# A change to a kernel

A Trainium2 kernel in raw Bass. Each change is traced through the code before it is run; then its result is given, and at the end why.

## The inputs

From the reference program:

~~~python
kernel_name = 'mk_seq_postln_d2_jaxref_r4_7f6b8a'
~~~

The reference program's inputs, by name, type and shape:

~~~text
L0_attn_x: float32 [2, 1024, 512]
L0_attn_wq: float32 [512, 512]
L0_attn_wk: float32 [512, 512]
L0_attn_wv: float32 [512, 512]
L0_attn_wo: float32 [512, 512]
L0_attn_lambda_q1: float32 [16]
L0_attn_lambda_k1: float32 [16]
L0_attn_lambda_q2: float32 [16]
L0_attn_lambda_k2: float32 [16]
L0_attn_subln_w: float32 [32]
L0_ffn_gate_w: int32 [2048, 512]
L0_ffn_gate_scale: float32 [2048]
L0_ffn_up_w: int32 [2048, 512]
L0_ffn_up_scale: float32 [2048]
L0_ffn_down_w: int32 [512, 2048]
L0_ffn_down_scale: float32 [512]
L1_attn_Wq: float32 [512, 512]
L1_attn_Wk: float32 [128, 512]
L1_attn_Wv: float32 [128, 512]
L1_attn_Wo: float32 [512, 512]
L1_attn_lambda_q1: float32 [16]
L1_attn_lambda_k1: float32 [16]
L1_attn_lambda_q2: float32 [16]
L1_attn_lambda_k2: float32 [16]
L1_attn_ln_w: float32 [32]
L1_ffn_weight: float32 [512, 512]
L1_ffn_scale_weight: float32 [512]
L1_ffn_bias: float32 [512]
~~~

## The kernel

This version passes the check below. Parts that the changes do not touch are left out, as marked.

~~~python
import math
from contextlib import ExitStack
import concourse.bass as bass
from concourse import mybir
F32 = mybir.dt.float32
BF16 = mybir.dt.bfloat16
I32 = mybir.dt.int32
F32R = mybir.dt.float32r
ALU = mybir.AluOpType
ACT = mybir.ActivationFunctionType
AX = mybir.AxisListType
ds = bass.ds
P = 128
B, T, D = 2, 1024, 512
TOK = B * T
KD = D // P
CH = 512
NCH = TOK // CH
NT = TOK // P
HD = 16
VD = 2 * HD
NH = D // VD
KV_HEADS = 4
PARTS = 2
# ... lines 25 to 28 left out
SROWS = len(Q_PART) * HD
FROWS = SROWS + 2
HALF = P // 2
STACK_LOADS = 2 * (len(Q_PART) + len(K_PART))
KT = T // P
QC = T // CH
QPC = CH // P
HEADS = B * NH
SBUF_ALIGN = 32
GT = 2
GROUPS = FT // GT
GROUP_BUFFERS = 2
H_SIZE = GROUP_BUFFERS * GT * CH
WRITTEN_OUT = 6
GW = KD * GT * P
EPS = 1e-5
LAMBDA_INIT = 0.8 - 0.6 * math.exp(-0.3 * 12)
# ... lines 46 to 56 stand in the diff
class Layer:
    def __init__(self, name, k_dims, v_dims, causal, pattern, first_pairs, copied_after):
        self.name, self.k_dims, self.v_dims, self.causal = name, k_dims, v_dims, causal
        self.k_heads = 2 if k_dims == D else 1
        self.q_tiles, self.k_tiles = D // P, k_dims // P
        self.units = NCH * (self.q_tiles + self.k_tiles)
        tiles = list(range(self.q_tiles + self.k_tiles))
        early = [0, self.q_tiles] + [m for m in tiles if m not in (0, self.q_tiles)]
        self.tile = [(c, m) for c in range(NCH) for m in (early if c else tiles)]
        self.steps = [(qc, kt, max(0, kt - QPC * qc) * P if causal else 0)
                      for qc in range(QC) for kt in range(QPC * (qc + 1) if causal else KT)]
        self.pairs = []
        for qt in range(KT):
            keys = (qt + 1) * P if causal else T
            for kc in range(-(-keys // CH)):
                self.pairs.append((qt, kc, min(CH, keys - kc * CH), causal and kc == qt // QPC))
        self.masking = [u for u, x in enumerate(self.pairs) if x[3]]
        self.qc_last = [max(s for s, x in enumerate(self.steps) if x[0] == qc) for qc in range(QC)]
        self.pattern, self.first_pairs, self.copied_after = pattern, first_pairs, copied_after
        self.items = self.projections() + self.heads()
        later = [x[1] for x in self.items[self.items.index(("shift", 0)):] if x[0] == "unit"]
        self.shift_store = later[1] if len(later) > 1 else None
        self.filled_at, self.bank_at = {}, {}
        bank = fills = 0
        for item in self.items:
            if item[0] == "pair":
                self.bank_at["maxima", *item[1:], 0], self.bank_at["maxima", *item[1:], 1] = bank, bank + 1
                fills += 1
                self.filled_at["maxima", *item[1:], 0] = self.filled_at["maxima", *item[1:], 1] = fills
                bank += 2
            elif item[0] in ("maxima", "shift", "turn"):
                fills += 1
                self.bank_at[item], self.filled_at[item] = bank, fills
                bank += 1
    def projections(self):
        MT = self.q_tiles + self.k_tiles
# ... lines 93 to 100 stand in the diff
            out.append(item)
            if shift_at == i:
                out.append(("shift", 0))
            while i >= start and at * (len(work) - start) < self.first_pairs * (i + 1 - start):
                out.append(("pair", *divmod(at, len(self.pairs))))
                at += 1
                if at == len(self.pairs):
                    shift_at = i + 1
        return out
    def heads(self):
        S, U = len(self.steps), len(self.pairs)
        done = {"score": [SUM_LAG] * 2, "maxima": [self.first_pairs] * 2, "sum": 0, "shift": 1}
        out, turns = [("score", *divmod(i, S), sub) for i in range(SUM_LAG) for sub in range(2)], []
        def take(name, size, sub):
            at = done[name][sub]
            done[name][sub] += 1
            if at < HEADS * size:
                out.append((name, *divmod(at, size), sub))
        for _ in range(HEADS):
            for what in self.pattern:
                if what in "SUV":
                    for _ in range(2 if what == "S" else 1):
                        take("score", S, 0 if done["score"][0] == done["score"][1] else 1)
                elif what in "PQR":
                    for sub in {"P": (0, 1), "Q": (0,), "R": (1,)}[what]:
                        take("maxima", U, sub)
                elif what == "X" and done["shift"] < HEADS:
                    out.append(("shift", done["shift"]))
                    done["shift"] += 1
                elif what == "T" and turns:
                    out.append(("turn", *turns.pop(0)))
                elif what == "W":
                    n, s = divmod(done["sum"], S)
                    out.append(("sum", n, s))
                    done["sum"] += 1
                    if s in self.qc_last:
                        turns.append((n, self.qc_last.index(s)))
        return out + [("turn", *t) for t in turns]
    def masked_before(self, n, u):
        at = self.masking.index(u)
        return (n, self.masking[at - 1]) if at else (n - 1, self.masking[-1])
    def v_column(self, n):
        tile = (n // NH) * KT
        col = (n % NH) * VD if self.v_dims == D else ((n % NH) // (NH // KV_HEADS)) * VD
# ... lines 145 to 154 stand in the diff
        self.offset = -(-nc.sbuf_base // SBUF_ALIGN) * SBUF_ALIGN
        self.whole = ctx.enter_context(nc.sbuf_tensor(name, [P, size], F32))
    def taken_by(self, user, shape, dtype, at=0):
        return self.nc.alloc_sbuf_tensor_at(f"{self.name}_{user}", shape, dtype, offset=self.offset + 4 * at)
class Split:
    def __init__(self, hi, lo):
        self.hi, self.lo = hi, lo
    def __getitem__(self, at):
        return Split(self.hi[at], self.lo[at])
def product(pe, out, terms, start=True, stop=True):
    passes = [x for lhs, rhs in terms for x in ((lhs.hi, rhs.hi), (lhs.hi, rhs.lo), (lhs.lo, rhs.hi))]
    for i, (lhs, rhs) in enumerate(passes):
        last = pe.matmul(out, lhs, rhs, start=start and i == 0, stop=stop and i == len(passes) - 1)
    return last
def wait_from_first(engine, semaphore, count):
    if not isinstance(count, int) or count > 0:
        engine.wait_ge(semaphore, count)
def attention_phase(nc, L, xT, q_parts_d, k_parts_d, v_sb, attn_area, w_first, neg_lambda, C, early_q, early_k, loads, w_d=None,
                    x_stage=None, xT_d=None):
    S, U, KH, MT = len(L.steps), len(L.pairs), L.k_heads, L.q_tiles + L.k_tiles
    PAIRS = HEADS // 2
    widths = [D, L.k_dims, L.v_dims]
    first_load = xT_d is not None
    attn = attn_area.whole
    with ExitStack() as ctx:
        sb = lambda n, s, d: ctx.enter_context(nc.sbuf_tensor(f"{L.name}_{n}", s, d))
        ps = lambda n, s, d: ctx.enter_context(nc.psum_tensor(f"{L.name}_{n}", s, d))
        sem = lambda n: ctx.enter_context(nc.semaphore(f"{L.name}_{n}"))
        w_at = [KD * sum(widths[:i]) for i in range(3)]
        staged = [attn_area.whole[:, w_first + at:w_first + at + KD * x].rearrange("p (k n) -> p k n", k=KD)
                  for at, x in zip(w_at, widths)]
        w_area = Area(ctx, nc, f"{L.name}_w_hi", max(KD * sum(widths), PRING * 2 * CH + CH + 2 * QPC * VD))
        w = [Split(w_area.taken_by(f"w{n}", [P, KD, x], F32R, at),
                   attn_area.taken_by(f"{L.name}_w{n}_lo", [P, KD, x], F32R, w_first + at))
             for n, at, x in zip("qkv", w_at, widths)]
        part = [[sb(f"part{r}{i}", [P, CH], F32R) for i in range(PARTS)] for r in range(PART_BUFFERS)]
        q = [early_q] + [xT.hi[:, 2 * (i % 2):2 * (i % 2) + 2, (i // 2) * T:(i // 2 + 1) * T] for i in range(PAIR_RING)]
        k = [early_k] + [xT.lo[:, 2 * (i % 2):2 * (i % 2) + KH, (i // 2) * T:(i // 2 + 1) * T] for i in range(PAIR_RING)]
        prob = [w_area.taken_by(f"prob{i}", [P, 2, CH], F32, i * 2 * CH) for i in range(PRING)]
        sums = w_area.taken_by("sums", [P, CH], F32, PRING * 2 * CH)
        half = w_area.taken_by("half", [P, QPC, 2, VD], F32, PRING * 2 * CH + CH)
        ones_rows = attn_area.taken_by(f"{L.name}_ones_rows", [2, T], F32R, NT * D - T)
        ones = sb("ones", [P, VD], F32)
        maxima = sb("maxima", [P, 2, 2 * KT, 2], F32)
        shift = sb("shift", [P, 2 * KT], F32)
        shift_rows = [sb(f"shift_rows{i}", [2 * KT, P], F32R) for i in range(2)]
        if L.causal:
# ... lines 202 to 209 stand in the diff
            w_in, x_in = [None, sem("w_in1"), sem("w_in2")], [None] + [sem(f"x_in{c}") for c in range(1, NCH)]
            pool_hi, pool_lo = sem("pool_hi"), sem("pool_lo")
        split_hi, split_lo = sem("split_hi"), sem("split_lo")
        qk_done, v_done, v_kept = sem("qk_done"), sem("v_done"), sem("v_kept")
        part_hi, part_lo = sem("part_hi"), sem("part_lo")
        stored = [sem(f"stored{r}") for r in range(PART_BUFFERS)]
        q_in = [sem(f"q_in{i}") for i in range(PAIR_RING + 1)]
        shift_in = sem("shift_in")
        ready = sem("ready")
        scored, exped, masked, summed, out_copied = (sem("scored"), sem("exped"), sem("masked"), sem("summed"),
                                                     sem("out_copied"))
        filled, freed = sem("filled"), sem("freed")
        shift_made, shift_copied = sem("shift_made"), sem("shift_copied")
        out_recip, out_kept = sem("out_recip"), sem("out_kept")
        loaded = sem("loaded")
        block = ctx.enter_context(nc.Block())
        jobs = [(staged[0][:, i, :], w[0][:, i, :], None) for i in range(KD)]
        if first_load:
            jobs += [(x_stage[:, i, 0:CH], xT[:, i, 0:CH], None) for i in range(KD)]
# ... lines 229 to 231 left out
        def slot(p):
            return 1 + (p - 1) % PAIR_RING if p else 0
# ... lines 234 to 236 left out
        def diagonal(s):
            qc, kt, _ = L.steps[s]
            return L.causal and kt >= QPC * qc
        def selected(n, s):
            return n * sum(diagonal(i) for i in range(S)) + sum(diagonal(i) for i in range(s + 1))
        @block.sync
        def _(sp):
            def load(p):
                i = slot(p)
# ... lines 246 to 248 left out
                elif p > PAIR_RING:
                    sp.wait_ge(scored, (p - PAIR_RING + 1) * 4 * S)
                else:
                    wait_stored(QC * MT)
                    sp.wait_ge(v_done, NT // B * ((i - 1) // 2 + 1))
                for sub in range(2):
                    for at in range(len(Q_PART)):
                        rows = slice(HALF * sub + at * HD, HALF * sub + (at + 1) * HD)
                        kept = slice(Q_PART[at] * HD, (Q_PART[at] + 1) * HD)
                        first = 4 * p + sub
                        sp.dma_start(q[i][rows, :, :].bitcast(F32), q_parts_d[first:first + 3:2, kept, :].rearrange("s r t -> r s t")
# ... lines 260 to 262 left out
                        sp.dma_start(k[i][rows, :, :].bitcast(F32), k_parts_d[heads, kept, :].rearrange("s r t -> r s t")
                                     ).then_inc(q_in[i], 16)
                    if p <= PAIR_RING:
                        for h in range(KH):
                            sp.dma_start(k[i][HALF * sub + SROWS:HALF * sub + FROWS, h, :].bitcast(F32),
                                         ones_rows[:, :].bitcast(F32)).then_inc(q_in[i], 16)
            def shift_row(n):
                sp.wait_ge(shift_copied, 2 * (n + 1))
                for sub in range(2):
                    for i in range(2):
                        row = HALF * sub + SROWS + i
                        sp.dma_start(q[slot(n // 2)][row:row + 1, n % 2, :].bitcast(F32),
                                     shift_rows[i][sub * KT:(sub + 1) * KT, :].bitcast(F32)).then_inc(shift_in, 16)
            def load_w(i):
                sp.dma_start(staged[i], w_d[i].rearrange("(k p) n -> p k n", p=P)).then_inc(w_in[i], 16)
            def load_x(c):
                cols = slice(c * CH, (c + 1) * CH)
                sp.dma_start(x_stage[:, :, cols], xT_d.rearrange("(k p) n -> p k n", p=P)[:, :, cols]
                             ).then_inc(x_in[c], 16)
            def store(u):
                c, m = L.tile[u]
                dst, mm, dims = (q_parts_d, m, D) if m < L.q_tiles else (k_parts_d, m - L.q_tiles, L.k_dims)
                first = (c // QC) * (dims // HD) + mm * (P // HD)
                sp.wait_ge(part_lo, u + 1)
                for i in range(PARTS):
                    sp.dma_start(dst[first:first + P // HD, i * HD:(i + 1) * HD, (c % QC) * CH:(c % QC + 1) * CH],
                                 part[u % PART_BUFFERS][i][:, :].bitcast(F32)).then_inc(stored[u % PART_BUFFERS], 16)
            def wait_stored(units):
                for r in range(PART_BUFFERS):
                    sp.wait_ge(stored[r], 16 * PARTS * len(range(r, units, PART_BUFFERS)))
# ... lines 293 to 297 left out
            for what, *at in L.items:
                if what == "unit":
# ... lines 300 to 304 left out
                elif what == "values" and at[0] in (NT // B - 1, NT // B + QPC - 1):
                    load(1 + at[0] // (NT // B))
                elif what == "score":
# ... lines 308 to 310 left out
            wait_stored(L.units)
            load(3)
            load(4)
            for n in range(1, HEADS):
# ... lines 315 to 317 left out
            sp.wait_ge(shift_in, 64 * HEADS)
        @block.gpsimd
        def _(pool):
            pool.memset(ones_rows[:, :].bitcast(F32), 1.0).then_inc(ready, 1)
            if L.causal:
                pool.memset(mask[:, :], 0.0).then_inc(mask_made, 1)
                pool.wait_ge(mask_made, 1)
                pool.affine_select(out=mask[:, CH - P:CH], in_=mask[:, CH - P:CH], compare_op=ALU.is_ge, fill=MASKED,
                                   base=0, pattern=[[-1, P]], channel_multiplier=1).then_inc(mask_made, 1)
            if first_load:
                for c in range(1, NCH):
                    pool.wait_ge(x_in[c], 16)
                    for i in range(KD):
                        at = (slice(None), i, slice(c * CH, (c + 1) * CH))
                        pool.tensor_copy(xT.hi[at], x_stage[at]).then_inc(pool_hi, 1)
                        pool.wait_ge(pool_hi, (c - 1) * KD + i + 1)
                        pool.tensor_tensor(xT.lo[at], x_stage[at], xT.hi[at], ALU.subtract).then_inc(pool_lo, 1)
            for n in range(HEADS):
                for s in range(S):
# ... lines 337 to 343 stand in the diff
                    pool.wait_ge(summed, 2 * S)
                    for dst, src in loads:
                        pool.dma_start(dst, src).then_inc(loaded, 16)
            pool.wait_ge(loaded, 16 * len(loads))
        @block.tensor
        def _(pe):
            def take_bank(item):
                if L.bank_at[item] >= RING:
                    pe.wait_ge(freed, L.bank_at[item] - RING + 1)
            def pair(n, u, subs=(0, 1)):
                qt, kc, keys, _ = L.pairs[u]
                i = slot(n // 2)
                if u == 0:
                    pe.wait_ge(q_in[i], pair_loaded(n // 2))
                for sub in subs:
                    take_bank(("maxima", n, u, max(subs)))
                    rows = slice(HALF * sub, HALF * sub + SROWS)
                    filling = pe.matmul(p_ring[:, L.bank_at["maxima", n, u, sub] % RING, 0:keys],
                                        q[i][rows, n % 2, qt * P:(qt + 1) * P],
                                        k[i][rows, L.k_head(n), kc * CH:kc * CH + keys], start=True, stop=True)
                filling.then_inc(filled, 1)
            def turn_shift(n):
                pe.wait_ge(shift_made, n + 1)
                take_bank(("shift", n))
                pe.matmul(p_ring[0:2 * KT, L.bank_at["shift", n] % RING, 0:P], shift[:, :], C.ident[:, :], start=True,
# ... lines 369 to 383 stand in the diff
                step = n * S + s
                first, final = kt == 0, s == L.qc_last[qc]
                if step == 0:
                    pe.wait_ge(v_kept, NT)
                if first and n + qc:
                    pe.wait_ge(out_copied, QC * n + qc)
# ... lines 390 to 396 stand in the diff
                    for i, lhs in enumerate((v, ones[:, :])):
                        r0 = (2 * sub + i) * VD
                        summing = pe.matmul(p_out[r0:r0 + VD, off:CH], lhs, prob[step % PRING][:, sub, off:CH],
                                            start=first, stop=final)
                summing.then_inc(summed, 1)
            def turn(n, qc):
                pe.wait_ge(out_copied, QC * n + qc + 1)
                take_bank(("turn", n, qc))
                for i in range(QPC):
# ... lines 406 to 417 stand in the diff
                    pe.wait_ge(split_lo, qk_jobs)
                if first_load and c and m == 0:
# ... lines 420 to 435 stand in the diff
                if what == "unit":
                    unit(*at)
                elif what == "values":
                    values(*at)
                elif what == "pair":
                    pair(*at)
                elif what == "maxima":
                    pair(*at[:2], at[2:])
                elif what == "score":
                    score(*at)
                elif what == "sum":
                    sum_up(*at)
                elif what == "turn":
                    turn(*at)
                else:
                    turn_shift(*at)
        @block.scalar
        def _(act):
            def copy_out(n, qc):
                act.wait_ge(summed, n * S + L.qc_last[qc] + 1)
                if n + qc:
# ... lines 457 to 470 stand in the diff
                    act.wait_ge(came, 16)
                act.activation(to.hi, src, ACT.Copy).then_inc(split_hi, 1)
            for what, *at in L.items:
                if what == "unit":
                    u = at[0]
# ... lines 476 to 497 stand in the diff
                qt, kc, keys, masking = L.pairs[u]
                if u == 0 and n >= 2:
                    dve.wait_ge(shift_made, n - 1)
                for sub in subs:
                    dve.wait_ge(filled, L.filled_at["maxima", n, u, sub])
                    to = maxima[:, n % 2, sub * KT + qt, kc:kc + 1]
                    scores = p_ring[:, L.bank_at["maxima", n, u, sub] % RING, 0:keys]
                    if masking:
                        if (n, u, sub) == (0, L.masking[0], 0):
                            dve.wait_ge(mask_made, 2)
                        before = (n, u) > (0, L.masking[0]) and L.masked_before(n, u)
                        if before:
                            dve.wait_ge(freed, L.bank_at["maxima", before[0], before[1], sub] + 1)
                        dve.tensor_tensor_reduce(masked_scores[sub][:, 0:keys], scores, mask[:, CH - keys:CH], 1.0, MASKED,
# ... lines 512 to 514 left out
            def make_shift(n):
                dve.wait_ge(freed, max(L.bank_at["maxima", n, U - 1, sub] for sub in range(2)) + 1)
                if n:
                    dve.wait_ge(filled, L.filled_at["shift", n - 1])
                dve.tensor_reduce(shift[:, :], maxima[:, n % 2, :, :], AX.X, ALU.max, negate=True).then_inc(shift_made, 1)
            def copy_shift(n):
                turned = p_ring[0:2 * KT, L.bank_at["shift", n] % RING, 0:P]
                dve.wait_ge(filled, L.filled_at["shift", n])
# ... lines 523 to 530 left out
            def keep(n, qc):
                kept, bank = QC * n + qc, L.bank_at["turn", n, qc]
                dve.wait_ge(filled, L.filled_at["turn", n, qc])
                cols = p_ring[:, bank % RING, :].rearrange("p (b s w) -> p b s w", b=QPC, s=2)
                if kept:
                    dve.wait_ge(out_kept, kept)
                dve.reciprocal(recip[:, :, :, 0], cols[:, :, :, VD]).then_inc(out_recip, 1)
                dve.wait_ge(out_recip, kept + 1)
                dve.tensor_tensor(half[:, :, :, :], cols[:, :, :, 0:VD], recip[:, :, :, :].to_broadcast([P, QPC, 2, VD]),
                                  ALU.mult).then_inc(freed, 1)
                dve.wait_ge(freed, bank + 1)
                tiles = attn[:, :].rearrange("p (t c) -> p t c", c=D)
                tile = (n // NH) * KT + qc * QPC
                to = tiles[:, tile:tile + QPC, (n % NH) * VD:(n % NH + 1) * VD]
                dve.scalar_tensor_tensor(
                    out=to, in0=half[:, :, 1, :], scalar=neg_lambda, in1=half[:, :, 0, :],
                    op0=ALU.mult, op1=ALU.add).then_inc(out_kept, 1)
            dve.memset(ones[:, :], 1.0).then_inc(ready, 1)
            dve.memset(maxima[:, :, :, :], -3e38).then_inc(ready, 1)
            dve.wait_ge(ready, 3)
            for i, (src, to, _) in enumerate(jobs):
                dve.wait_ge(split_hi, i + 1)
                dve.tensor_tensor(to.lo, src, to.hi, ALU.subtract).then_inc(split_lo, 1)
            for what, *at in L.items:
# ... lines 555 to 561 stand in the diff
                    if at[1] == U - 1:
                        make_shift(at[0])
                elif what == "maxima":
                    reduce(*at[:2], at[2:])
                    if at[1] == U - 1 and L.bank_at[what, *at] > L.bank_at[what, *at[:2], 1 - at[2]]:
                        make_shift(at[0])
                elif what == "shift":
                    copy_shift(*at)
                elif what == "turn":
                    keep(*at)
def tile_pipeline(engine, *stages, written_out=WRITTEN_OUT):
    def step(i, par, live=lambda t: True):
        for lag, f in stages:
            if live(i - lag):
                f(i - lag, (par - lag) % 2)
    for i in range(written_out):
        step(i, i % 2, lambda t: t >= 0)
    if written_out < NT:
        with engine.Fori(0, (NT - written_out) // 2, 1) as j:
            for par in range(2):
                step(2 * j + (written_out + par), par)
    for i in range(NT, NT + max(lag for lag, _ in stages)):
        step(i, i % 2, lambda t: t < NT)
def mix_phase(nc, name, attn, wo_area, norm_w, x, xT, C, loads, convert=None):
    with ExitStack() as ctx:
        sb = lambda n, s, d: ctx.enter_context(nc.sbuf_tensor(f"{name}_{n}", s, d))
        ps = lambda n, s, d: ctx.enter_context(nc.psum_tensor(f"{name}_{n}", s, d))
        sem = lambda n: ctx.enter_context(nc.semaphore(f"{name}_{n}"))
        wo_stage = wo_area.whole[:, :].rearrange("p (k n) -> p k n", k=KD)
        wo = Split(sb("wo_hi", [P, KD, D], F32R), wo_area.taken_by(f"{name}_wo_lo", [P, KD, D], F32R))
        square = sb("square", [P, D], F32)
# ... lines 593 to 595 left out
        normed = [sb(f"normed{i}", [P, D], F32) for i in range(2)]
# ... lines 597 to 602 left out
        p_nT = ps("p_nT", [P, 2, KD, P], F32)
        p_o = ps("p_o", [P, 2, D], F32)
        p_yT = ps("p_yT", [P, 2, KD, P], F32)
# ... lines 606 to 613 left out
        block = ctx.enter_context(nc.Block())
# ... lines 615 to 623 left out
        def _(dve):
            def invert(t, par):
# ... lines 626 to 630 left out
                dve.tensor_tensor(normed[par][:, :].rearrange("p (h w) -> p h w", w=VD),
                                  attn[:, ds(t * D, D)].rearrange("p (h w) -> p h w", w=VD),
                                  inv_rms[:, :].unsqueeze(2).to_broadcast([P, NH, VD]), ALU.mult).then_inc(scaled, 1)
# ... lines 634 to 649 left out
            def mean_squares(t, par):
                dve.wait_ge(squared, t + 1)
                wait_from_first(dve, rooted, t)
                dve.tensor_reduce(mean_sq[:, :], square[:, :].rearrange("p (h w) -> p h w", w=VD), AX.X,
# ... lines 654 to 673 left out
        def _(act):
            def root(t, par):
                act.wait_ge(summed, t + 1)
                wait_from_first(act, inverted, t)
                act.activation(rms[:, :], mean_sq[:, :], ACT.Sqrt, bias=C.eps[:, 0:1], scale=1.0 / VD
                               ).then_inc(rooted, 1)
            def deviation(t, par):
                act.wait_ge(stat2, t + 1)
                wait_from_first(act, rstd_done, t)
                act.activation(std[:, :], mv[:, 1:2], ACT.Sqrt, bias=C.eps[:, 0:1]).then_inc(std_done, 1)
            def turned_value(t, par):
                act.wait_ge(turned, t + 1)
                wait_from_first(act, projected, t - 1)
                act.activation(normed_T[par].hi[:, :, :], p_nT[:, par, :, :], ACT.Copy).then_inc(turned_hi, 1)
            def squares(t, par):
                wait_from_first(act, summed, t)
                act.activation(square[:, :], attn[:, ds(t * D, D)], ACT.Square).then_inc(squared, 1)
# ... lines 691 to 694 left out
            def y_value(t, par):
                act.wait_ge(y_turned, t + 1)
                act.activation(xT.hi[:, :, ds(t * P, P)], p_yT[:, par, :, :], ACT.Copy).then_inc(y_hi, 1)
            for k in range(KD):
                act.wait_ge(wo_scaled, k + 1)
                act.activation(wo.hi[:, k, :], wo_stage[:, k, :], ACT.Copy).then_inc(wo_hi, 1)
# ... lines 701 to 703 left out
        def _(pe):
            def turn(t, par):
                pe.wait_ge(scaled, t + 1)
                wait_from_first(pe, turned_lo, t - 1)
                for i in range(KD):
                    last = pe.transpose(p_nT[:, par, i, :], normed[par][:, i * P:(i + 1) * P], C.ident[:, :])
                last.then_inc(turned, 1)
            def project(t, par):
                pe.wait_ge(turned_lo, t + 1)
                wait_from_first(pe, added, t - 1)
                product(pe, p_o[:, par, :], [(normed_T[par][:, i, :], wo[:, i, :]) for i in range(KD)]
                        ).then_inc(projected, 1)
            def turn_y(t, par):
                pe.wait_ge(y_done, t + 1)
                wait_from_first(pe, y_lo, t - 1)
                for i in range(KD):
                    last = pe.transpose(p_yT[:, par, i, :], x[:, t, i * P:(i + 1) * P], C.ident[:, :])
                last.then_inc(y_turned, 1)
            pe.wait_ge(wo_lo, KD)
            tile_pipeline(pe, (3, project), (5, turn_y), (1, turn), written_out=NT)
def convert_weights(pool, area, done=None):
    for i in range(3):
        piece = area.whole[:, i * GW:(i + 1) * GW]
        converted = pool.tensor_scalar(piece, piece.bitcast(I32), 1.0, -ZERO_POINT, ALU.mult, ALU.add)
        if done is not None:
            converted.then_inc(done, 1)
# ... lines 730 to 734 left out
def ffn_phase(nc, weights, areas, d_scale, room, scales, x, xT, C, loads):
    name = "ffn"
    with ExitStack() as ctx:
        sb = lambda n, s, d: ctx.enter_context(nc.sbuf_tensor(f"{name}_{n}", s, d))
        ps = lambda n, s, d: ctx.enter_context(nc.psum_tensor(f"{name}_{n}", s, d))
        sem = lambda n: ctx.enter_context(nc.semaphore(f"{name}_{n}"))
        w = [Split(sb(f"w{i}_hi", [P, 3 * GW], F32R), area.taken_by("lo", [P, 3 * GW], F32R))
             for i, area in enumerate(areas)]
        stage = [area.whole[:, :].bitcast(I32) for area in areas]
        real = [area.whole[:, :] for area in areas]
        cut = lambda i, part, **sizes: Split(*(a[:, part * GW:(part + 1) * GW].rearrange("p (k n) -> p k n", **sizes)
                                               for a in (w[i].hi, w[i].lo)))
        wg, wu, wd = ([cut(i, part, k=k) for i in range(2)] for part, k in ((0, KD), (1, KD), (2, GT)))
        h_shape = [P, GROUP_BUFFERS, GT, CH]
        h = Split(room.taken_by("h_hi", h_shape, F32R), room.taken_by("h_lo", h_shape, F32R, H_SIZE))
        h_full = [sb(f"h{i}", [P, CH], F32) for i in range(2)]
        silu = [sb(f"silu{i}", [P, CH], F32) for i in range(2)]
# ... lines 752 to 755 left out
        p_g = ps("p_g", [P, 2, CH], F32)
        p_u = ps("p_u", [P, 2, CH], F32)
        p_d = ps("p_d", [P, QPC, D], F32)
# ... lines 759 to 766 left out
        block = ctx.enter_context(nc.Block())
# ... lines 768 to 794 left out
        def _(pe):
            def gate_up(n, c, par):
                for i in range(GT):
                    m = n * GT + i
                    at = slice(c * CH, (c + 1) * CH)
                    wait_from_first(pe, silu_done, m - 1)
                    product(pe, p_g[:, i % 2, :], [(wg[par][:, k, i * P:(i + 1) * P], xT[:, k, at]) for k in range(KD)]
                            ).then_inc(g_done, 1)
                    wait_from_first(pe, h_done, m - 1)
                    product(pe, p_u[:, i % 2, :], [(wu[par][:, k, i * P:(i + 1) * P], xT[:, k, at]) for k in range(KD)]
                            ).then_inc(u_done, 1)
            def down(n, c, par, banks):
                pe.wait_ge(h_lo, GT * n + GT)
                for t in range(QPC):
                    wait_from_first(pe, added, n * QPC + t + 1 - banks)
                    product(pe, p_d[:, t % banks, :],
                            [(h[:, c % 2, i, t * P:(t + 1) * P], wd[par][:, i, :]) for i in range(GT)]
                            ).then_inc(d_done, 1)
            def turn(c):
                for t in range(QPC):
# ... lines 815 to 817 left out
                    for i in range(KD):
                        last = pe.transpose(p_yT[:, t % 2, i, :], x[:, u, i * P:(i + 1) * P], C.ident[:, :])
                    last.then_inc(y_turned, 1)
            def group(g, par):
                pe.wait_ge(w_lo, 3 * g + 3)
                for c in range(NCH):
# ... lines 824 to 828 left out
                    if isinstance(g, int) and g and c >= 2:
                        turn(c - 2)
            over_groups(pe, group)
            down(GROUPS * NCH - 1, NCH - 1, 1, 2)
            turn(NCH - 2)
            turn(NCH - 1)
        @block.scalar
        def _(act):
            def gate_up(g, c, par):
                n = g * NCH + c
                for i in range(GT):
# ... lines 840 to 848 left out
                    act.activation(h.hi[:, c % 2, i, :], h_full[i % 2][:, :], ACT.Copy).then_inc(h_hi, 1)
            def prepare(g, par, i):
# ... lines 851 to 855 left out
                act.activation(w[par].hi[:, piece], real[par][:, piece], ACT.Copy).then_inc(w_hi, 1)
            def deviation(c):
                act.wait_ge(stat2, (c + 1) * QPC)
                wait_from_first(act, rstd_done, c)
                act.activation(std[:, :], mv[:, :, 1], ACT.Sqrt, bias=C.eps[:, 0:1]).then_inc(std_done, 1)
# ... lines 861 to 865 left out
            def y_value(c):
                for t in range(QPC):
                    u = c * QPC + t
                    act.wait_ge(y_turned, u + 1)
                    act.activation(xT.hi[:, :, u * P:(u + 1) * P], p_yT[:, t % 2, :, :], ACT.Copy).then_inc(y_hi, 1)
# ... lines 871 to 889 left out
        def _(dve):
# ... lines 891 to 935 left out
            def prepare(g, par, i):
# ... lines 937 to 940 left out
                if i == 2:
                    wait_from_first(dve, w_real, 3 * g)
                    for k in range(GT):
                        cols = slice(2 * GW + k * D, 2 * GW + (k + 1) * D)
# ... lines 945 to 968 left out
def linear_phase(nc, w_area, scale, bias, x, xT, out_d, C):
    name = "lin"
    BANKS = 4
    with ExitStack() as ctx:
        sb = lambda n, s, d: ctx.enter_context(nc.sbuf_tensor(f"{name}_{n}", s, d))
        ps = lambda n, s, d: ctx.enter_context(nc.psum_tensor(f"{name}_{n}", s, d))
        sem = lambda n: ctx.enter_context(nc.semaphore(f"{name}_{n}"))
        w_stage = w_area.whole[:, :].rearrange("p (k n) -> p k n", k=KD)
        w = Split(sb("w_hi", [P, KD, D], F32R), w_area.taken_by("lin_w_lo", [P, KD, D], F32R))
# ... lines 978 to 981 left out
        p_o = ps("p_o", [P, 2, D], F32)
# ... lines 983 to 987 left out
        block = ctx.enter_context(nc.Block())
        tile = lambda t: x[:, ds(t, 1), :].squeeze(1)
        @block.sync
        def _(sp):
            for t in range(NT):
                sp.wait_ge(y_done, t + 1)
                sp.dma_start(out_d[t * P:(t + 1) * P, :], x[:, t, :]).then_inc(stored, 16)
            sp.wait_ge(stored, 16 * NT)
        @block.gpsimd
        def _(pool):
            with pool.Fori(0, NT, 1) as t:
                pool.tensor_tensor(tile(t), tile(t), bias, ALU.add).then_inc(biased, 1)
        @block.tensor
        def _(pe):
            def project(t, par):
                wait_from_first(pe, added, t - 1)
                product(pe, p_o[:, par, :], [(xT[:, i, t * P:(t + 1) * P], w[:, i, :]) for i in range(KD)]
                        ).then_inc(o_done, 1)
            pe.wait_ge(w_lo, KD)
            tile_pipeline(pe, (0, project), written_out=NT)
        @block.scalar
        def _(act):
            def deviation(t, par):
                act.wait_ge(stat2, t + 1)
                wait_from_first(act, rstd_done, t)
                act.activation(std[:, :], mv[:, 1:2], ACT.Sqrt, bias=C.eps[:, 0:1]).then_inc(std_done, 1)
# ... lines 1014 to 1017 left out
            for k in range(KD):
                act.wait_ge(w_scaled, k + 1)
                act.activation(w.hi[:, k, :], w_stage[:, k, :], ACT.Copy).then_inc(w_hi, 1)
# ... lines 1021 to 1049 left out
def setup_phase(nc, C, lambdas, neg_lambda, norm_ws, norm_w, loads):
    with ExitStack() as ctx:
        sb = lambda n, s, d: ctx.enter_context(nc.sbuf_tensor(f"set_{n}", s, d))
        sem = lambda n: ctx.enter_context(nc.semaphore(f"set_{n}"))
# ... lines 1054 to 1059 left out
        block = ctx.enter_context(nc.Block())
        @block.sync
        def _(sp):
            for dst, src in loads:
                sp.dma_start(dst, src).then_inc(rest_in, 16)
            for l in range(2):
# ... lines 1066 to 1069 left out
                for i in range(P // VD):
                    sp.dma_start(norm_w[i * VD:(i + 1) * VD, l:l + 1], norm_ws[l].unsqueeze(1)).then_inc(rest_in, 16)
            sp.wait_ge(rest_in, 16 * (len(loads) + 2 * (P // VD)))
        @block.gpsimd
        def _(pool):
            pool.memset(C.ident[:, :], 0.0).then_inc(blank, 1)
            pool.memset(C.eps[:, :], EPS).then_inc(blank, 1)
            pool.wait_ge(blank, 2)
            pool.affine_select(out=C.ident[:, :], in_=C.ident[:, :], compare_op=ALU.not_equal, fill=1.0, base=0,
# ... lines 1079 to 1090 left out
        def _(act):
            act.wait_ge(products, 2)
            act.activation(lam[:, :, :], dots[:, :, :], ACT.Exp).then_inc(exps, 1)
def program(nc, A, out):
    dram = lambda n, s, d: nc.dram_tensor(n, s, d, kind="Internal").ap()
    q_parts = [dram(f"q_parts{l}", (B * D // HD, PARTS * HD, T), F32) for l in range(2)]
    k_parts = [dram(f"k_parts{l}", (B * L.k_dims // HD, PARTS * HD, T), F32) for l, L in enumerate((L0, L1))]
    x0 = A["L0_attn_x"].rearrange("b t d -> (b t) d")
    out = out.rearrange("b t d -> (b t) d")
    with ExitStack() as ctx:
        sb = lambda n, s, d: ctx.enter_context(nc.sbuf_tensor(n, s, d))
        C = Constants()
        C.ident = sb("ident", [P, P], F32)
        C.eps = sb("eps", [P, 1], F32)
# ... lines 1105 to 1107 left out
        x_area = Area(ctx, nc, "x", NT * D)
        x = x_area.whole
        x_tiles = x[:, :].rearrange("p (t c) -> p t c", c=D)
        xT_rooms = [Area(ctx, nc, f"xT{i}", KD * TOK) for i in range(2)]
        xT = Split(*(room.taken_by("all", [P, KD, TOK], F32R) for room in xT_rooms))
        attn_area = Area(ctx, nc, "attn", NT * D)
        attn = attn_area.whole
        wo_area = Area(ctx, nc, "wo", KD * D)
# ... lines 1116 to 1119 left out
        setup_phase(
            nc, C, [[A[f"L{l}_attn_lambda_{x}"] for x in ("q1", "k1", "q2", "k2")] for l in range(2)], neg_lambda,
            [A["L0_attn_subln_w"], A["L1_attn_ln_w"]], norm_w,
            [(attn[:, 0:KD * D].rearrange("p (k n) -> p k n", k=KD), by_k(qkv0_w[0])),
             (x_stage[:, :, 0:CH], by_k(A["x_T"])[:, :, 0:CH]),
             (scales[:, 0, :], A["L0_ffn_gate_scale_T"]), (scales[:, 1, :], A["L0_ffn_up_scale_T"])])
        with ExitStack() as layer:
            v_sb = layer.enter_context(nc.sbuf_tensor("v_all0", [P, NT * L0.v_dims], F32))
            attention_phase(nc, L0, xT, q_parts[0], k_parts[0], v_sb, attn_area, 0, neg_lambda[0][:, 0:1], C,
                            x_area.taken_by("early_q", [P, 2, TOK], F32R)[:, :, 0:T],
                            x_area.taken_by("early_k", [P, 2, TOK], F32R, 2 * TOK)[:, :, 0:T],
                            [(x_tiles, x0.rearrange("(t p) d -> p t d", p=P)), (wo_stage, by_k(A["L0_attn_wo_T"]))],
                            qkv0_w, x_stage, A["x_T"])
        with ExitStack() as layer:
            ffn_areas = [Area(layer, nc, f"ffn_w{i}", 3 * GW) for i in range(2)]
            d_scale = layer.enter_context(nc.sbuf_tensor("d_scale", [P, D], F32))
            w_gud = [by_k(A[f"L0_ffn_{w}_w_T"]) for w in ("gate", "up", "down")]
            loads = [(d_scale[:, :], A["L0_ffn_down_scale"].partition_broadcast(P))]
            mix_phase(nc, "mix0", attn, wo_area, norm_w[:, 0:1], x_tiles, xT, C,
                      loads + ffn_group_loads(ffn_areas[0].whole[:, :].bitcast(I32), w_gud, 0), ffn_areas[0])
            qkv1_loads, w_at = [], 2 * H_SIZE
            for w in ("Wq", "Wk", "Wv"):
                src = by_k(A[f"L1_attn_{w}_T"])
                width = KD * src.shape[2]
                qkv1_loads.append((attn[:, w_at:w_at + width].rearrange("p (k n) -> p k n", k=KD), src))
                w_at += width
            ffn_phase(nc, w_gud, ffn_areas, d_scale, attn_area, scales, x_tiles, xT, C, qkv1_loads)
        with ExitStack() as layer:
            v_sb = layer.enter_context(nc.sbuf_tensor("v_all1", [P, NT * L1.v_dims], F32))
# ... lines 1149 to 1151 left out
            attention_phase(nc, L1, xT, q_parts[1], k_parts[1], v_sb, attn_area, 2 * H_SIZE, neg_lambda[1][:, 0:1], C,
                            early_q[:, :, :], early_k[:, :, :], [(wo_stage, by_k(A["L1_attn_Wo_T"]))])
            early.close()
            lin_area = Area(layer, nc, "lin_w", KD * D)
            lin_rows = layer.enter_context(nc.sbuf_tensor("lin_rows", [P, 2, D], F32))
            mix_phase(nc, "mix1", attn, wo_area, norm_w[:, 1:2], x_tiles, xT, C,
# ... lines 1158 to 1160 left out
            linear_phase(nc, lin_area, lin_rows[:, 0, :], lin_rows[:, 1, :], x_tiles, xT, out, C)
# ... lines 1162 to 1167 left out
def kernel(**inputs):
# ... lines 1169 to 1181 left out
    out = nc.dram_tensor("out", (B, T, D), F32, kind="ExternalOutput").ap()
# ... lines 1183 to 1185 left out
~~~

## The check

Each version is built for the chip and then run in the instruction-level simulator with its race detector on. The run must end, and the outputs must be finite and agree with the reference within bounds. A version can fail by a data race, a semaphore race, a deadlock, NaN or inf, wrong values, a read of memory that it has not written, or a refusal by the build. The simulator fills memory that was never written with NaN and refuses most reads of bytes that still belong to an earlier tile.

## Change 1, to the kernel above

~~~diff
--- before.py
+++ after.py
@@ -46,11 +46,11 @@
 MASKED = -1e30
 ZERO_POINT = 128.0
 PRING = 4
-RING = 4
-SCORE_BANKS = 3
-WORK_BANKS = 4
+RING = 3
 PAIR_RING = 4
 SUM_LAG = 2
+QK_BANKS = 3
+V_BANKS = 2
 PART_BUFFERS = 3
 EARLY_UNITS = 4
 LOAD_SLOTS = 6
@@ -93,8 +93,6 @@
         work = []
         for c in range(NCH):
             work += [("unit", c * MT + m) for m in range(MT)] + [("values", c * QPC + t) for t in range(QPC)]
-        self.work_at = {x: i % WORK_BANKS for i, x in enumerate(work)}
-        self.work_ahead = {x: work[i - WORK_BANKS] if i >= WORK_BANKS else None for i, x in enumerate(work)}
         out, at, shift_at = [], 0, None
         start = MT + QPC + EARLY_UNITS - 1 + LOAD_SLOTS
         for i, item in enumerate(work):
@@ -145,10 +143,10 @@
         return tile, col
     def k_head(self, n):
         return n % 2 if self.k_heads == 2 else 0
-L0 = Layer("l0", D, D, False, "SQRWTURSQRWWVUQVQRWWQRQUVURWQRVUQVWURQVURWXVURQWWQVQRSWUVURQRWVUQVPWWUVQRURWWTV",
-           24, (5, 3))
-L1 = Layer("l1", D // 4, D // 4, True, "QQRSWRSQRUVQWRSUQRWWTSQVWXTRSUPWWRPSQVWWRQUVPSQURWWWV",
-           20, (5, 3))
+L0 = Layer("l0", D, D, False, "VVPWVRQVURWWUQURQVWTSSPWURUQWVRQSRWUQRUWUQVURQWXTWWRVVPUWVVRQWRQUURWWRQVQWVUQ",
+           24, (3, 1))
+L1 = Layer("l1", D // 4, D // 4, True, "UUVURWRQVVRWQSQQWWRVQSVQWXWRQRWRVUVQRVWQRUUUVRWQVRUUQUTTWWWQR",
+           20, (2, 2))
 class Area:
     def __init__(self, ctx, nc, name, size):
         self.nc, self.name = nc, name
@@ -202,8 +200,10 @@
             masked_scores = [sb(f"masked_scores{i}", [P, CH], BF16) for i in range(2)]
             mask, mask_made = sb("mask", [P, CH], F32), sem("mask_made")
         recip = sb("recip", [P, QPC, 2, 1], F32)
-        p_work = ps("p_work", [P, WORK_BANKS, CH], F32)
-        p_score, p_out = p_work[:, 0:SCORE_BANKS, :], p_work[:, SCORE_BANKS, :]
+        p_work = ps("p_work", [P, QK_BANKS + V_BANKS, CH], F32)
+        p_qk, p_v = p_work[:, 0:QK_BANKS, :], p_work[:, QK_BANKS:QK_BANKS + V_BANKS, :]
+        p_score = p_work[:, 0:4, :].rearrange("p (i s) c -> p i s c", s=2)
+        p_out = p_work[:, 4, :]
         p_ring = ps("p_ring", [P, RING, CH], F32)
         w_in = x_in = 3 * [None]
         if first_load:
@@ -337,7 +337,7 @@
                     if diagonal(s):
                         off = L.steps[s][2]
                         part = prob[(n * S + s) % PRING][:, :, off:off + P]
-                        pool.wait_ge(exped, 2 * (n * S + s + 1))
+                        pool.wait_ge(exped, n * S + s + 1)
                         pool.affine_select(out=part, in_=part, compare_op=ALU.is_ge, fill=0.0, base=0,
                                            pattern=[[0, 2], [1, P]], channel_multiplier=-1).then_inc(masked, 1)
                 if n == 1:
@@ -369,15 +369,17 @@
                           stop=True).then_inc(filled, 1)
             def score(n, s, sub):
                 qc, kt, off = L.steps[s]
-                i, at = slot(n // 2), 2 * (n * S + s) + sub
-                if at < SCORE_BANKS:
-                    pe.wait_ge(v_kept, NT - WORK_BANKS + 1 + at)
-                else:
-                    pe.wait_ge(exped, at - SCORE_BANKS + 1)
+                i, step = slot(n // 2), n * S + s
+                if step == 0:
+                    pe.wait_ge(part_lo, L.units)
+                elif step == 1:
+                    pe.wait_ge(v_kept, NT - 1)
                 if s == 0 and sub == 0:
                     pe.wait_ge(shift_in, 64 * (n + 1))
+                if step >= 2:
+                    pe.wait_ge(exped, step - 1)
                 rows = slice(HALF * sub, HALF * sub + FROWS)
-                pe.matmul(p_score[:, at % SCORE_BANKS, off:CH], k[i][rows, L.k_head(n), kt * P:(kt + 1) * P],
+                pe.matmul(p_score[:, step % 2, sub, off:CH], k[i][rows, L.k_head(n), kt * P:(kt + 1) * P],
                           q[i][rows, n % 2, qc * CH + off:(qc + 1) * CH], start=True, stop=True).then_inc(scored, 1)
             def sum_up(n, s):
                 qc, kt, off = L.steps[s]
@@ -390,7 +392,7 @@
                 if diagonal(s):
                     pe.wait_ge(masked, selected(n, s))
                 else:
-                    pe.wait_ge(exped, 2 * (step + 1))
+                    pe.wait_ge(exped, step + 1)
                 tile, col = L.v_column(n)
                 v = v_sb[:, (tile + kt) * L.v_dims + col:(tile + kt) * L.v_dims + col + VD]
                 for sub in range(2):
@@ -406,12 +408,6 @@
                     turning = pe.transpose(p_ring[:, L.bank_at["turn", n, qc] % RING, i * P:(i + 1) * P],
                                            sums[:, i * P:(i + 1) * P], C.ident[:, :])
                 turning.then_inc(filled, 1)
-            def wait_work_bank(*item):
-                ahead = L.work_ahead[item]
-                if ahead and ahead[0] == "unit":
-                    pe.wait_ge(part_lo, ahead[1] + 1)
-                elif ahead:
-                    pe.wait_ge(v_kept, ahead[1] + 1)
             def unit(u):
                 c, m = L.tile[u]
                 if u == 0:
@@ -420,16 +416,18 @@
                     pe.wait_ge(pool_lo, KD * c)
                 if u == L.q_tiles:
                     pe.wait_ge(split_lo, qk_jobs + KD)
-                wait_work_bank("unit", u)
+                if u >= QK_BANKS:
+                    pe.wait_ge(part_lo, u + 1 - QK_BANKS)
                 lhs, mm = (w[0], m) if m < L.q_tiles else (w[1], m - L.q_tiles)
-                product(pe, p_work[:, L.work_at["unit", u], :],
+                product(pe, p_qk[:, u % QK_BANKS, :],
                         [(lhs[:, i, mm * P:(mm + 1) * P], xT[:, i, c * CH:(c + 1) * CH]) for i in range(KD)]
                         ).then_inc(qk_done, 1)
             def values(t):
                 if t == 0:
                     pe.wait_ge(split_lo, qk_jobs + 2 * KD)
-                wait_work_bank("values", t)
-                product(pe, p_work[:, L.work_at["values", t], 0:L.v_dims],
+                if t >= V_BANKS:
+                    pe.wait_ge(v_kept, t + 1 - V_BANKS)
+                product(pe, p_v[:, t % V_BANKS, 0:L.v_dims],
                         [(xT[:, i, t * P:(t + 1) * P], w[2][:, i, :]) for i in range(KD)]).then_inc(v_done, 1)
             pe.wait_ge(ready, 3)
             for what, *at in L.items:
@@ -457,14 +455,13 @@
                     before = ("turn", n, qc - 1) if qc else ("turn", n - 1, QC - 1)
                     act.wait_ge(filled, L.filled_at[before])
                 act.activation(sums[:, :], p_out[:, :], ACT.Copy).then_inc(out_copied, 1)
-            def exp(n, s, sub):
+            def exp(n, s):
                 qc, kt, off = L.steps[s]
                 step = n * S + s
-                at = 2 * step + sub
-                act.wait_ge(scored, at + 1)
+                act.wait_ge(scored, 2 * (step + 1))
                 if step >= PRING:
                     act.wait_ge(summed, step - PRING + 1)
-                act.activation(prob[step % PRING][:, sub, off:CH], p_score[:, at % SCORE_BANKS, off:CH], ACT.Exp,
+                act.activation(prob[step % PRING][:, :, off:CH], p_score[:, step % 2, :, off:CH], ACT.Exp,
                                scale=HD ** -0.5).then_inc(exped, 1)
             for i, (src, to, came) in enumerate(jobs):
                 if came:
@@ -476,22 +473,21 @@
                     act.wait_ge(qk_done, u + 1)
                     if u >= PART_BUFFERS:
                         act.wait_ge(stored[u % PART_BUFFERS], 16 * PARTS * (u // PART_BUFFERS))
-                    act.activation(part[u % PART_BUFFERS][0][:, :], p_work[:, L.work_at["unit", u], :], ACT.Copy
+                    act.activation(part[u % PART_BUFFERS][0][:, :], p_qk[:, u % QK_BANKS, :], ACT.Copy
                                    ).then_inc(part_hi, 1)
                 elif what == "values":
                     t = at[0]
                     act.wait_ge(v_done, t + 1)
-                    act.activation(v_sb[:, t * L.v_dims:(t + 1) * L.v_dims], p_work[:, L.work_at["values", t], 0:L.v_dims], ACT.Copy
+                    act.activation(v_sb[:, t * L.v_dims:(t + 1) * L.v_dims], p_v[:, t % V_BANKS, 0:L.v_dims], ACT.Copy
                                    ).then_inc(v_kept, 1)
             copies = {}
             for n in range(HEADS):
                 for qc, s in enumerate(L.qc_last):
-                    at = 2 * (n * S + s) + 1 + L.copied_after[qc]
-                    copies.setdefault(min(at, 2 * HEADS * S - 1), []).append((n, qc))
-            for at in range(2 * HEADS * S):
-                exp(*divmod(at // 2, S), at % 2)
-                for done in copies.get(at, []):
-                    copy_out(*done)
+                    copies.setdefault(min(n * S + s + L.copied_after[qc], HEADS * S - 1), []).append((n, qc))
+            for step in range(HEADS * S):
+                exp(*divmod(step, S))
+                for at in copies.get(step, []):
+                    copy_out(*at)
         @block.vector
         def _(dve):
             def reduce(n, u, subs=(0, 1)):
@@ -555,7 +551,7 @@
                 if what == "unit":
                     u = at[0]
                     dve.wait_ge(part_hi, u + 1)
-                    dve.tensor_tensor(part[u % PART_BUFFERS][1][:, :], p_work[:, L.work_at["unit", u], :],
+                    dve.tensor_tensor(part[u % PART_BUFFERS][1][:, :], p_qk[:, u % QK_BANKS, :],
                                       part[u % PART_BUFFERS][0][:, :], ALU.subtract).then_inc(part_lo, 1)
                 elif what == "pair":
                     reduce(*at)
~~~

### Trace

1. The diff, hunk by hunk.
 - Constants: `RING` 4→3, `SCORE_BANKS`/`WORK_BANKS` go, `QK_BANKS = 3` and `V_BANKS = 2` come.
 - `projections`: the `work_at`/`work_ahead` maps go.
 - `L0`, `L1`: new item patterns and `copied_after` of (3, 1) and (2, 2).
 - PSUM: `p_work` has 5 banks; `p_qk` is banks 0-2, `p_v` 3-4, `p_score` 0-3 as (step parity, sub), `p_out` 4; `p_ring` has 3.
 - gpsimd, `score`, `sum_up`, `exp`: `exped` now counts steps, not halves.
 - `unit`, `values` and their ACT and DVE readers: new banks, and `wait_work_bank` is replaced by waits on `part_lo` and `v_kept`.
 - ACT loop: one `exp` per step, copies keyed by step.

2. Space and legality. 5 + 3 = 8 banks of 2 KiB, exactly PSUM. `exp` reads `p_score[:, step % 2, :, off:CH]`, two banks and at most 1024 fp32 per partition. The Trainium skill's page of advanced engine details says trn2 may read several PSUM banks in one instruction. Every score matmul still writes inside one bank (`[..., sub, off:CH]`). Legal.

3. Do units and values still wait for their banks? Unit 3 reuses bank 0 and waits `part_lo >= 1`, the DVE subtract, which is the bank's last reader because it waits `part_hi`. Values 2 reuses bank 3 and waits `v_kept >= 1`. The last, t=15, sits in bank 4 and waits `v_kept >= 14`, covering t=13. Each is closed by its own printed wait.

4. Handover from projection to score. Step 0 writes banks 0 and 1 after `part_lo >= L.units`. Step 1 writes 2 and 3; bank 3 last held t=14, and `v_kept >= 15` covers it. Bank 4 last held t=15, and the first sum waits `v_kept >= NT`. Step 2 waits `exped >= 1`, and step k waits k-1, so exp k-2 has left the same two banks. `exp` waits `scored >= 2*(step+1)`. No unordered access here.

5. Ring of 3. A pair taking banks b and b+1 waits `freed >= (b+1)-3+1`, the slot of b-2; DVE frees in item order, and b-3 is freed earlier still. Enough.

6. `L0` pattern. S=16, U=16. Counts: W 16, halves from S/U/V 32, Q+P 13+3=16, R+P 13+3=16. The score lead is greatest just before W9: halves 26 with 8 sums. Step 12 needs exp 10, which needs `summed >= 7`, and 8 are issued. At X both subs have had 10 maxima, and 8 are needed. Consistent.

7. `L0` copies. The second T is past W9. Does W9 (first sum of qc 1) get its copy? It waits `out_copied >= 2n+1`, so copy_out(n,0), placed after exp 16n+10. Score 10 is issued before W9. copy_out(n,0) waits the fill of turn (n-1,1). That turn is pushed at W16 of the previous iteration and popped by the first T, after W4 of this one, before W9. W1 of the next head waits copy_out(n,1), after exp of the next head's step 0, whose scores are halves 33-34 of the 36 issued by then; it needs the fill of turn (n,0), popped by the T after W9. `L0` gets through.

8. `L1` pattern, causal: steps 4 + 8 = 12, `qc_last` = [3, 11], U=12. Cut in fours: UUVU RWRQ VVRW QSQQ WWRV QSVQ WXWR QRWR VUVQ RVWQ RUUU VRWQ VRUU QUTT WWWQ R. W = 1+1+2+2+1+1+1+3 = 12; halves 24; Q 12; R 12. Score lead: step 13 is issued with 9 sums and needs exp 11, hence `summed >= 8`. At X: Q 6, R 4, needed 32-... corrected in the next step.

9. Corrected shift count: `first_pairs` 20 and two heads need 24, so 4 maxima per sub are needed before X; 6 and 4 are there. The totals hold.

10. `L1` turns. Question: does each turn come before the copy that overwrites `sums`? Turns are pushed when `s in self.qc_last`: (n,0) at W4, (n,1) at W12. Both T stand together after W9 and before W10. Iteration 0: at TT the list holds (0,0) only; the first T emits it, and the second does nothing because of `elif what == "T" and turns`. W12 then pushes (0,1). Iteration 1: W4 pushes (1,0). W5 and W6 stand in "WXWR", long before TT. TT then emits (0,1) and (1,0).

11. What W5 of n=1 waits for: it is s=4, qc=1, kt=0, so `first` holds, and `if first and n + qc: pe.wait_ge(out_copied, QC * n + qc)` asks for 3. The third increment is copy_out(1,0). ACT runs copies in step order: (0,0) after exp 5, (0,1) after exp 13, (1,0) after exp 12+3+2 = 17. Earlier ones pass: (0,1) needs the fill of turn (0,0), emitted in iteration 0. Exp 17 needs scores of step 17, issued by "QSQQ" of iteration 1, and `summed >= 14`, met by W2.

12. copy_out(1,0) has qc=0, so `before = ("turn", n - 1, QC - 1)` = (0,1), and `act.wait_ge(filled, L.filled_at[before])`. That fill is made by PE's `turn(0, 1)`, which PE issues at TT of iteration 1, after W5 in its program. `filled_at` numbers fills in item order and all fills come from PE in that order, so nothing else can bring `filled` there. PE stands at W5 for `out_copied >= 3`; ACT stands in copy_out(1,0) for `filled`. Neither can move. The old `L1` pattern had its first T between W4 and W5, which popped (n-1,1) in time.

13. Remaining places. gpsimd waits `exped >= n*S+s+1` for step s, correct in step units. `scored` still counts halves, matching `(p - PAIR_RING + 1) * 4 * S`. Neither adds a fault. The omitted lines in the sync and DVE loops cannot issue PE's turn earlier.

14. Weighing. No unordered access or refused operand shows on the printed lines through layer 0. The cycle PE W5 → copy_out(1,0) → turn (0,1) → after W5 in layer 1's second head is met on every schedule. The forecast is a deadlock.

Verdict before the run: it deadlocks (chance of passing: 3 in 100).

### Result

The version deadlocked.

~~~text
DeadlockException: Deadlock detected!
simulate(): machine quiescent with 10 timeline(s) still parked — deadlock:
  Core 0: ACT waits for PE, PE waits for ACT.
  The program has branches, so an instruction said to be still to come may never run.
  Core 0: ACT is stuck at I-24496 (Activation, kernel.py:457): l1_filled (Sem211) is 57 and must be >= 71. PE I-19044 (Matmult, kernel.py:368) would add 1, but comes 6 instructions after I-19037, where PE is stuck; 786 more instructions would add to it.
  Core 0: PE is stuck at I-19037 (EventSemaphore, just before kernel.py:401): l1_out_copied (Sem210) is 2 and must be >= 3. ACT I-24496 (Activation, kernel.py:457) would add 1, but ACT is stuck at it; 61 more instructions would add to it.
  Core 0: PL is stuck at I-17749 (TensorScalarAffineSelect, kernel.py:341): l1_exped (Sem207) is 18 and must be >= 21. ACT I-24499 (Activation, kernel.py:464) would add 1, but comes 2 instructions after I-24496, where ACT is stuck; 365 more instructions would add to it.
  Core 0: SP is stuck at I-17423 (DMACopy, kernel.py:274): l1_shift_copied (Sem214) is 4 and must be >= 6. DVE I-26076 (TensorCopy, kernel.py:521) would add 1, but c
~~~

## Trying a fix

Step 12 found this cycle. `l1_out_copied` 2 of 3 is W5 of head 1; `l1_filled` 57 of 71 is copy_out(1, 0) awaiting turn (0, 1), because after W5 the pattern issues one shift, 12 maxima, then that turn: 14 fills. One T must precede W5.

~~~diff
--- before.py
+++ after.py
@@ -146,5 +146,5 @@
 L0 = Layer("l0", D, D, False, "VVPWVRQVURWWUQURQVWTSSPWURUQWVRQSRWUQRUWUQVURQWXTWWRVVPUWVVRQWRQUURWWRQVQWVUQ",
            24, (3, 1))
-L1 = Layer("l1", D // 4, D // 4, True, "UUVURWRQVVRWQSQQWWRVQSVQWXWRQRWRVUVQRVWQRUUUVRWQVRUUQUTTWWWQR",
+L1 = Layer("l1", D // 4, D // 4, True, "UUVURWRQVVRWQSQQWWRVQSVQTWXWRQRWRVUVQRVWQRUUUVRWQVRUUQUTWWWQR",
            20, (2, 2))
 class Area:
~~~

The early T emits (0, 0) in iteration 0 and (n-1, 1) later, before W5; the other emits (n, 0) before the next head's W1. In iteration 0 the early turn needs exp 5; 16 halves, steps 0 to 7, are already issued. Bank and fill numbers follow the item order. The totals of scores, sums and maxima stay. The remaining risk is a later layer 1 fault that the stop hid, in a left-out line; it looks small. Chance of passing: 88 in 100.

The patched version passed the check.

The pass confirms that the moved T, now before W5, breaks the cycle; the patched version was not run on a chip. It cures the fault and gives up only the change's pairing of both T after W9. "One T must precede W5" holds while `sums` is a single buffer and no T stands after W12. "the other emits (n, 0)" fails in iteration 0: the early T emits (0, 0), and the later one finds `turns` empty.

## Why change 1 failed

The deciding rule comes from the code: each of the two awaited increments lies behind the other engine's wait, in that other engine's program. A chip would be expected to hang too (not run). The Trainium skill's page on debugging hangs lists unsatisfiable semaphore waits as a usual cause.

The original kernel had a T between W4 and W5.

The trace in hindsight. The forecast was right, and by the right cause. One count is short: step 7 has 36 halves issued by W1 of the next head, but two V stand before that W1, so it is 38; halves 33-34 are among them either way and its conclusion stands. Step 12 decided it, resting on steps 10 and 11. Step 8's unfinished shift count is completed in step 9 with 4 per sub.

The failing run settles that layer 0 finishes and that layer 1 stops at head 1's W5. Step 5 relied on DVE freeing banks in item order, and part of `reduce` is left out. The patched version passed, so the check met no second fault behind the first.

To carry over. When an item order or copy schedule is redrawn around a single shared buffer, check over two iterations that each drain which a refill waits for is issued before the consumer that waits for that refill.
